# A change to a kernel

A Trainium2 kernel in raw Bass. Each change is traced through the code before it is run; then its result is given, and at the end why.

## The inputs

From the reference program:

~~~python
kernel_name = 'mk_adj_resnorm_d2_adj_r2_29b0ca'
~~~

The reference program's inputs, by name, type and shape:

~~~text
x: float32 [4096, 128]
adj: float32 [4096, 4096]
L0_gnn_W: float32 [128, 128]
L0_gnn_a: float32 [4, 64]
L1_gnn_x2: float32 [4096, 128]
L1_gnn_eps1: float32 [1]
L1_gnn_eps2: float32 [1]
L1_gnn_W1: float32 [3, 128, 128]
L1_gnn_b1: float32 [3, 128]
L1_gnn_W2: float32 [3, 128, 128]
L1_gnn_b2: float32 [3, 128]
L1_gnn_Wm: float32 [128, 256]
L1_gnn_bm: float32 [128]
~~~

## The kernel

This version passes the check below.

~~~python
from contextlib import ExitStack
import concourse.bass as bass
from concourse import mybir
F32 = mybir.dt.float32
F16 = mybir.dt.float16
F8 = mybir.dt.float8e4
U8 = mybir.dt.uint8
I32 = mybir.dt.int32
ALU = mybir.AluOpType
ACT = mybir.ActivationFunctionType
X = mybir.AxisListType.X
RMAX = bass.bass_isa.ReduceOp.max
P = 128
Q = 32
NB = P // Q
K = 4
FP8_ONE = 56.0
STEP_GAIN = 2.0 ** 60
SPLIT = 2.0 ** 11
HP_TOP = 2.0 ** 13
Y_GAIN = 2.0 ** 10
RING = 4
ACT_STEPS = 10
SLOPE = 0.2
LN_EPS = 1e-5
def gat_gin_resnorm_kernel(nc, x, adj, w, a, x2, eps1, eps2, w1, b1, w2, b2, wm, bm, out):
    N, F = x.shape
    H, FH = a.shape[0], a.shape[1] // 2
    NT = N // P
    NC = NT // K
    CH = K * P
    JB = N // NB
    G = FH + 1
    HB = 4 * G
    ACC = H * HB + H * 2 * G
    BANK0 = 3 * HB
    L = w1.shape[0]
    with ExitStack() as ctx:
        def sb(name, shape, dt):
            return ctx.enter_context(nc.sbuf_tensor(name, shape, dt))
        def sem(name):
            return ctx.enter_context(nc.semaphore(name))
        s_dram = nc.dram_tensor("s_rows", [H, N], F32).ap()
        xs = sb("xs", [P, NT, F], F32)
        gat = sb("gat", [P, NT, F], F32)
        hv = sb("hv", [P, NT, H, HB], F16)
        rows = sb("rows", [P, 2, NB, JB], F32)
        mask = sb("mask", [P, 2, NB * JB], U8)
        maskT = sb("maskT", [P, 2, NC, CH], I32)
        ring = sb("ring", [P, RING, H, CH], I32)
        s_all = sb("s_all", [P, 2, H, CH], F32)
        sums = sb("sums", [P, K, ACC], F32)
        ident = sb("ident", [P, P], F32)
        wext = sb("wext", [P, F + 2 * H], F32)
        ds = sb("ds", [P, NT, 2 * H], F32)
        dneg = sb("dneg", [P, NT, H], F32)
        dbig = sb("dbig", [P, NT, H], F32)
        uw = sb("uw", [P, 2, NT, H], F32)
        top = sb("top", [P, H + 1], F32)
        topall = sb("topall", [P, H + 1], F32)
        hscale = sb("hscale", [P, 1], F32)
        rden = sb("rden", [P, K, H], F32)
        x2top = sb("x2top", [P, 4], F32)
        wt = sb("wt", [P, 2 * L + 2, P], F32)
        bias = sb("bias", [P, 2 * L], F32)
        bm_all = sb("bm_all", [P, F], F32)
        gain = sb("gain", [P, 2], F32)
        eps_all = sb("eps_all", [P, 2], F32)
        mean = sb("mean", [P, NT], F32)
        var = sb("var", [P, NT], F32)
        std = sb("std", [P, NT], F32)
        rstd = sb("rstd", [P, NT], F32)
        ps = ctx.enter_context(nc.psum_tensor("ps", [P, 8, 512], F32))
        flat_ring = ring[:].rearrange("p r h i -> p (r h i)").bitcast(F32)
        xT = flat_ring[:, 0:N]
        wraw = flat_ring[:, N:N + (2 * L + 2) * P].rearrange("p (l n) -> p l n", n=P)
        t_a = flat_ring[:, 0:NT * F].rearrange("p (t f) -> p t f", f=F)
        t_b = flat_ring[:, NT * F:2 * NT * F].rearrange("p (t f) -> p t f", f=F)
        s_rows = s_all[:].rearrange("p r h i -> p (r h i)")[0:H, :]
        flat_sums = sums[:].rearrange("p t n -> p (t n)")
        part = flat_sums[:, 0:2 * NT * G].rearrange("p (r t g) -> p r t g", r=2, g=G)
        a_all = flat_sums[:, 2 * NT * G:2 * NT * G + H * 2 * FH].rearrange("p (h f) -> p h f", h=H)
        vz = flat_sums[:, ACC * K - 2 * NT * H:ACC * K].rearrange("p (q t h) -> p q t h", q=2, h=H)
        yx = hv[:].rearrange("p t h n -> p (t h n)")[:, 0:4 * NT * F].rearrange(
            "p (q t f) -> p q t f", q=4, f=F)
        hid = s_all[:].rearrange("p r h i -> p (r h) i")
        res = flat_sums[:, 0:3 * K * F].rearrange("p (r k f) -> p r k f", r=3, f=F)
        ring8 = ring[:].rearrange("p r h i -> p (r h i)").bitcast(U8).rearrange(
            "p (r h i k) -> p r h i k", r=RING, h=H, k=K)
        ringf8 = ring[:].rearrange("p r h i -> p (r h i)").bitcast(F8).rearrange(
            "p (r h i k) -> p r h i k", r=RING, h=H, k=K)
        maskTf8 = maskT[:].rearrange("p r c i -> p (r c i)").bitcast(F8).rearrange(
            "p (r c i k) -> p r c i k", r=2, c=NC, k=K)
        x_v = x.rearrange("(b c w k) f -> b w c (k f)", b=NB, c=NC, w=Q)
        x2_v = x2.rearrange("(b c w k) f -> b w c (k f)", b=NB, c=NC, w=Q)
        out_v = out.rearrange("(b c w k) f -> c b w (k f)", b=NB, c=NC, w=Q)
        adj_v = adj.rearrange("(B c w k) (b j) -> c k b w B j", B=NB, c=NC, w=Q, b=NB)
        s_v = s_dram.rearrange("h (c i) -> c h i", i=CH)
        x_landed = sem("x_landed")
        w_landed = sem("w_landed")
        gin_w_landed = sem("gin_w_landed")
        x2_landed = sem("x2_landed")
        adj_landed = [sem(f"adj_landed{r}") for r in range(2)]
        s_stored = sem("s_stored")
        s_landed = [sem(f"s_landed{r}") for r in range(2)]
        out_stored = sem("out_stored")
        ident_zero = sem("ident_zero")
        ident_ready = sem("ident_ready")
        topall_ready = sem("topall_ready")
        wext_ready = sem("wext_ready")
        pe_pro = sem("pe_pro")
        act_pro = sem("act_pro")
        dve_pro = sem("dve_pro")
        chain = sem("chain")
        vz_ready = sem("vz_ready")
        uw_ready = sem("uw_ready")
        exp_ready = sem("exp_ready")
        part_ready = sem("part_ready")
        first_ready = sem("first_ready")
        rest_ready = sem("rest_ready")
        second_ready = sem("second_ready")
        masked = sem("masked")
        turned = sem("turned")
        act_steps = sem("act_steps")
        dve_steps = sem("dve_steps")
        b_ready = sem("b_ready")
        b_used = sem("b_used")
        acc_done = sem("acc_done")
        act_evac = sem("act_evac")
        dve_evac = sem("dve_evac")
        g_chain = sem("g_chain")
        den_ready = sem("den_ready")
        rden_ready = sem("rden_ready")
        combined = sem("combined")
        neg_ready = sem("neg_ready")
        elu_exp = sem("elu_exp")
        cent_ready = sem("cent_ready")
        sq_ready = sem("sq_ready")
        var_ready = sem("var_ready")
        std_ready = sem("std_ready")
        y_ready = sem("y_ready")
        y_first = sem("y_first")
        y_second = sem("y_second")
        x2_top = sem("x2_top")
        x2_topall = sem("x2_topall")
        x2_scale = sem("x2_scale")
        x2_first = sem("x2_first")
        x2_second = sem("x2_second")
        gin_done = sem("gin_done")
        hid_ready = sem("hid_ready")
        mlp_done = sem("mlp_done")
        merged = sem("merged")
        sum_ready = sem("sum_ready")
        o_sq = sem("o_sq")
        o_var = sem("o_var")
        o_std = sem("o_std")
        o_ready = sem("o_ready")
        passed = sem("passed")
        def wait(eng, s, value):
            if not isinstance(value, int) or value > 0:
                eng.wait_ge(s, value)
        def wait_apart(eng, counts):
            for q, v in counts:
                wait(eng, q, v)
            eng.sem_inc(passed, 1)
        def attention_chunks(eng, chunk):
            chunk(0, 0)
            chunk(1, 1)
            with eng.Fori(0, (NC - 2) // 2) as i:
                chunk(i * 2 + 2, 0)
                chunk(i * 2 + 3, 1)
        steps = [(k, h) for k in range(K) for h in range(H)]
        act_share, dve_share = steps[:ACT_STEPS], steps[ACT_STEPS:]
        block = ctx.enter_context(nc.Block())
        @block.sync
        def _(sp):
            sp.dma_start(wext[:, 0:F], w).then_inc(w_landed, 16)
            sp.dma_start(a_all, a.partition_broadcast(P)).then_inc(w_landed, 16)
            for b in range(NB):
                sp.dma_start(xs[b * Q:(b + 1) * Q, :, :].rearrange("p (c k) f -> p c (k f)", k=K),
                             x_v[b]).then_inc(x_landed, 16)
            def load_chunk(n, c):
                for t in range(K):
                    wait(sp, masked, n * K + t - 1)
                    for b in range(NB):
                        sp.dma_start(rows[b * Q:(b + 1) * Q, t % 2, :, :],
                                     adj_v[c, t, b]).then_inc(adj_landed[t % 2], 16)
            for l in range(L):
                sp.dma_start(wraw[:, l, :], w1[l]).then_inc(gin_w_landed, 16)
                sp.dma_start(wraw[:, L + l, :], w2[l]).then_inc(gin_w_landed, 16)
            sp.dma_start(wraw[:, 2 * L:2 * L + 2, :],
                         wm.rearrange("o (q i) -> o q i", q=2)).then_inc(gin_w_landed, 16)
            with nc.allow_non_contiguous_dma("a bias per partition"):
                sp.dma_start(bias[:, 0:L], b1.rearrange("l f -> f l")).then_inc(gin_w_landed, 16)
                sp.dma_start(bias[:, L:2 * L], b2.rearrange("l f -> f l")).then_inc(gin_w_landed, 16)
            sp.dma_start(bm_all[:], bm.partition_broadcast(P)).then_inc(gin_w_landed, 16)
            sp.dma_start(eps_all[:, 0:1], eps1.partition_broadcast(P)).then_inc(gin_w_landed, 16)
            sp.dma_start(eps_all[:, 1:2], eps2.partition_broadcast(P)).then_inc(gin_w_landed, 16)
            load_chunk(0, 0)
            with sp.Fori(1, NC) as n:
                load_chunk(n, n)
            with sp.Fori(0, NC) as n:
                load_chunk(n + NC, n)
        @block.gpsimd
        def _(pool):
            pool.memset(ident[:], 0.0).then_inc(ident_zero, 1)
            pool.wait_ge(ident_zero, 1)
            pool.affine_select(out=ident[:], in_=ident[:], compare_op=ALU.not_equal, fill=1.0, base=0,
                               pattern=[[-1, P]], channel_multiplier=1).then_inc(ident_ready, 1)
            pool.wait_ge(dve_pro, NC + NC)
            pool.dma_start(s_dram, s_rows).then_inc(s_stored, 16)
            pool.wait_ge(dve_pro, NC + NC + 1)
            pool.partition_all_reduce(topall[:], top[:], P, RMAX).then_inc(topall_ready, 1)
            pool.wait_ge(s_stored, 16)
            for n in range(2):
                pool.dma_start(s_all[:, n, :, :], s_v[n].partition_broadcast(P)).then_inc(s_landed[n], 16)
            def load_s(n, par):
                pool.wait_ge(act_steps, (n - 1) * NC)
                pool.wait_ge(dve_steps, (n - 1) * NC)
                pool.dma_start(s_all[:, par, :, :],
                               s_v[n].partition_broadcast(P)).then_inc(s_landed[par], 16)
            def combine(n, last=False):
                o = sums[:].rearrange("p t n -> p t n")
                full = o[:, :, 0:H * HB].rearrange("p t (h q g) -> p t h q g", h=H, q=4)
                az = o[:, :, H * HB:ACC].rearrange("p t (h q g) -> p t h q g", h=H, q=2)
                base = n * 4
                pool.wait_ge(act_evac, n * K + K)
                pool.wait_ge(dve_evac, n * K + K)
                for t in range(K):
                    last = pool.tensor_tensor(full[:, t, :, 2:4, :], az[:, t, :, :, :],
                                              full[:, t, :, 2:4, :], ALU.subtract)
                last.then_inc(g_chain, 1)
                wait_apart(pool, [(g_chain, base + 1)])
                for t in range(K):
                    last = pool.tensor_scalar(full[:, t, :, 1:4:2, :], full[:, t, :, 1:4:2, :],
                                              1.0 / SPLIT, None, ALU.mult)
                last.then_inc(g_chain, 1)
                pool.wait_ge(g_chain, base + 2)
                for t in range(K):
                    last = pool.tensor_tensor(full[:, t, :, 0:4:2, :], full[:, t, :, 0:4:2, :],
                                              full[:, t, :, 1:4:2, :], ALU.add)
                last.then_inc(g_chain, 1)
                pool.wait_ge(g_chain, base + 3)
                for q in range(2):
                    last = pool.tensor_tensor(
                        full[:, :, :, 2 * q, :], full[:, :, :, 2 * q, :],
                        uw[:, q, bass.ds(n * K, K), :].unsqueeze(3).to_broadcast([P, K, H, G]), ALU.mult)
                last.then_inc(g_chain, 1)
                pool.wait_ge(g_chain, base + 4)
                pool.tensor_tensor(full[:, :, :, 0, :], full[:, :, :, 0, :], full[:, :, :, 2, :],
                                   ALU.add).then_inc(den_ready, 1)
                pool.wait_ge(den_ready, n + 1)
                pool.wait_ge(rden_ready, n + 1)
                pool.tensor_tensor(
                    gat[:, bass.ds(n * K, K), :].rearrange("p t (h g) -> p t h g", h=H),
                    full[:, :, :, 0, 0:FH],
                    rden[:].unsqueeze(3).to_broadcast([P, K, H, FH]), ALU.mult).then_inc(combined, 1)
            pool.wait_ge(uw_ready, 2)
            combine(0)
            load_s(2, 0)
            combine(1)
            load_s(3, 1)
            with pool.Fori(0, (NC - 4) // 2) as i:
                combine(i * 2 + 2)
                load_s(i * 2 + 4, 0)
                combine(i * 2 + 3)
                load_s(i * 2 + 5, 1)
            combine(NC - 2)
            combine(NC - 1)
            pool.wait_ge(b_used, NC * NC)
            for b in range(NB):
                pool.dma_start(t_b[b * Q:(b + 1) * Q, :, :].rearrange("p (c k) f -> p c (k f)", k=K),
                               x2_v[b]).then_inc(x2_landed, 16)
            pool.wait_ge(x2_top, 1)
            pool.partition_all_reduce(x2top[:, 1:2], x2top[:, 0:1], P, RMAX).then_inc(x2_topall, 1)
            with pool.Fori(0, NC) as n:
                pool.wait_ge(o_ready, n + 1)
                for b in range(NB):
                    pool.dma_start(out_v[n, b],
                                   res[b * Q:(b + 1) * Q, 2, :, :].rearrange("p k f -> p (k f)")
                                   ).then_inc(out_stored, 16)
                pool.wait_ge(out_stored, (n + 1) * 16 * NB)
        @block.tensor
        def _(pe):
            pe.wait_ge(ident_ready, 1)
            pe.wait_ge(x_landed, 16 * NB)
            for g in range(NC):
                for k in range(K):
                    last = pe.transpose(ps[:, g, k * P:(k + 1) * P], xs[:, g * K + k, :], ident[:])
                last.then_inc(pe_pro, 1)
            pe.wait_ge(wext_ready, 1)
            for g in range(NC):
                pe.wait_ge(act_pro, g + 1)
                if g >= 4:
                    pe.wait_ge(act_pro, NC + g - 4 + 1)
                    pe.wait_ge(dve_pro, g - 4 + 1)
                if g == 0:
                    pe.wait_ge(act_pro, NC)
                for half in range(2):
                    bank = 2 * (g % 4) + half
                    for k in range(2):
                        t = g * K + 2 * half + k
                        last = pe.matmul(ps[:, bank, k * 256:k * 256 + F + 2 * H], xT[:, t * P:(t + 1) * P],
                                         wext[:], start=(k == 0), stop=(k == 1), skip_group_check=True)
                last.then_inc(pe_pro, 1)
            pe.wait_ge(act_pro, 2 * NC)
            pe.wait_ge(dve_pro, NC)
            for g in range(NC):
                pe.matmul(ps[0:H, g, :], wext[:, F + H:F + 2 * H], xT[:, g * CH:(g + 1) * CH],
                          start=True, stop=True).then_inc(pe_pro, 1)
            pe.wait_ge(gin_w_landed, 16 * (2 * L + 6))
            pe.wait_ge(dve_pro, 2 * NC)
            for j in range(2 * L + 2):
                last = pe.transpose(ps[:, j // 4, (j % 4) * P:(j % 4 + 1) * P], wraw[:, j, :], ident[:])
            last.then_inc(pe_pro, 1)
            pe.wait_ge(second_ready, 2 * H)
            pe.wait_ge(act_pro, 2 * NC + 1)
            def attend(n, par):
                for c in range(NC):
                    m = n * NC + c
                    wait_apart(pe, [(b_ready, m + 1)])
                    for t in range(K):
                        if c == 0:
                            wait_apart(pe, [(act_evac, n * K + (t + 1 - K)),
                                            (dve_evac, n * K + (t + 1 - K))])
                        for k in range(K):
                            cols = slice(t * P, (t + 1) * P)
                            for h in range(H):
                                bank, at = (2 * t, h * HB) if h < 3 else (2 * t + 1, 0)
                                mm = pe.matmul(ps[:, bank, at:at + HB], ringf8[:, c % RING, h, cols, k],
                                               hv[:, c * K + k, h, :],
                                               start=(c == 0 and k == 0 and h in (0, 3)),
                                               stop=(c == NC - 1 and k == K - 1), skip_group_check=True)
                            if t == K - 1 and k == K - 1:
                                mm.then_inc(b_used, 1)
                            mm = pe.matmul(ps[:, 2 * t + 1, HB:HB + H * 2 * G], maskTf8[:, par, c, cols, k],
                                           hv[:, c * K + k, :, 2 * G:4 * G],
                                           start=False, stop=(c == NC - 1 and k == K - 1),
                                           skip_group_check=True)
                        if c == NC - 1:
                            mm.then_inc(acc_done, 1)
            attention_chunks(pe, attend)
            def layers(n):
                def layer(l):
                    for q in range(2):
                        pe.wait_ge(hid_ready, n * (2 * L + 2) + 2 * l + q + 1)
                        pe.matmul(ps[:, 4 + q, :], wt[:, q * L + l, :], hid[:, 2 * q + l % 2, :],
                                  start=True, stop=True).then_inc(mlp_done, 1)
                def merge():
                    pe.wait_ge(hid_ready, n * (2 * L + 2) + 2 * L + 2)
                    wait(pe, sum_ready, n)
                    for k in range(K):
                        for q in range(2):
                            mm = pe.matmul(ps[:, 6, k * F:(k + 1) * F],
                                           hid[:, 2 * q + L % 2, k * P:(k + 1) * P], wt[:, 2 * L + q, :],
                                           start=(k == 0 and q == 0), stop=(q == 1), skip_group_check=True)
                    mm.then_inc(merged, 1)
                return [lambda l=l: layer(l) for l in range(L)] + [merge]
            def gather(n, par, before):
                work = layers(before) if before is not None else []
                wait_apart(pe, [(turned, n * K + (NC * K + K))])
                for c in range(NC):
                    if c == 0:
                        wait_apart(pe, [(hid_ready, n * (2 * L + 2) + (2 - 2 * (2 * L + 2)))])
                    for k in range(K):
                        for q in range(4):
                            mm = pe.matmul(ps[:, 2 * par + q // 2, :], yx[:, q, c * K + k, :],
                                           maskTf8[:, par, c, :, k],
                                           start=(c == 0 and k == 0 and q % 2 == 0),
                                           stop=(c == NC - 1 and k == K - 1 and q % 2 == 1))
                    if c == NC - 1:
                        mm.then_inc(gin_done, 1)
                    if work and c % 2 == 1:
                        work.pop(0)()
            pe.wait_ge(y_second, 1)
            pe.wait_ge(x2_second, 1)
            pe.wait_ge(act_evac, NC * K)
            pe.wait_ge(dve_evac, NC * K)
            gather(0, 0, None)
            gather(1, 1, 0)
            with pe.Fori(0, (NC - 2) // 2) as i:
                gather(i * 2 + 2, 0, i * 2 + 1)
                gather(i * 2 + 3, 1, i * 2 + 2)
            for step in layers(NC - 1):
                step()
        @block.scalar
        def _(act):
            for g in range(NC):
                act.wait_ge(pe_pro, g + 1)
                act.activation(xT[:, g * CH:(g + 1) * CH], ps[:, g, :], ACT.Copy).then_inc(act_pro, 1)
            for g in range(NC):
                act.wait_ge(pe_pro, NC + g + 1)
                for half in range(2):
                    t = g * K + 2 * half
                    last = act.activation(
                        gat[:, t:t + 2, :],
                        ps[:, 2 * (g % 4) + half, :].rearrange("p (k n) -> p k n", k=2)[:, :, 0:F], ACT.Copy)
                last.then_inc(act_pro, 1)
            act.wait_ge(exp_ready, 1)
            act.activation(vz[:, 0], ds[:, :, 0:H], ACT.Exp).then_inc(vz_ready, 1)
            act.activation(vz[:, 1], ds[:, :, 0:H], ACT.Exp, scale=SLOPE).then_inc(vz_ready, 1)
            act.wait_ge(exp_ready, 3)
            act.activation(uw[:, 0], uw[:, 0], ACT.Exp).then_inc(uw_ready, 1)
            act.activation(uw[:, 1], uw[:, 1], ACT.Exp, scale=-1.0).then_inc(uw_ready, 1)
            for j in range(2 * H):
                h, q = j // 2, j % 2
                act.wait_ge(part_ready, j + 1)
                act.activation(hv[:, :, h, 2 * q * G:(2 * q + 1) * G], part[:, j % 2],
                               ACT.Copy).then_inc(first_ready, 1)
                act.wait_ge(rest_ready, j + 1)
                act.activation(hv[:, :, h, (2 * q + 1) * G:(2 * q + 2) * G], part[:, j % 2],
                               ACT.Copy, scale=SPLIT).then_inc(second_ready, 1)
            act.wait_ge(pe_pro, 3 * NC + 1)
            act.activation(wt[:].rearrange("p l n -> p (l n)"),
                           ps[:, 0:2, :].rearrange("p b n -> p (b n)"), ACT.Copy).then_inc(act_pro, 1)
            act.wait_ge(act_pro, 2 * NC + 1)
            def evacuate(n):
                wait(act, combined, n)
                for t in range(K):
                    act.wait_ge(acc_done, n * K + (t + 1))
                    act.activation(sums[:, t, 0:BANK0], ps[:, 2 * t, 0:BANK0],
                                   ACT.Copy).then_inc(act_evac, 1)
            def compare(n, par):
                for c in range(NC):
                    m = n * NC + c
                    counts = [(b_used, m + (1 - RING))]
                    if c == 0:
                        counts.append((s_landed[par], (n + (2 - par)) * 8))
                    wait_apart(act, counts)
                    for k, h in act_share:
                        last = act.activation(ringf8[:, c % RING, h, :, k], s_all[:, par, h, :],
                                              ACT.Sigmoid, bias=dbig[:, c * K + k, h:h + 1],
                                              scale=STEP_GAIN, saturate=False)
                    last.then_inc(act_steps, 1)
                    if c == 1 and not (isinstance(n, int) and n == 0):
                        evacuate(n - 1)
            attention_chunks(act, compare)
            evacuate(NC - 1)
            act.wait_ge(neg_ready, 1)
            act.activation(t_a, t_a, ACT.Exp).then_inc(elu_exp, 1)
            act.wait_ge(x2_scale, 1)
            act.activation(yx[:, 2], t_b, ACT.Copy, scale=x2top[:, 2:3]).then_inc(x2_first, 1)
            act.wait_ge(cent_ready, 1)
            act.activation(t_a, xs[:], ACT.Square).then_inc(sq_ready, 1)
            act.wait_ge(var_ready, 1)
            act.activation(std[:], var[:], ACT.Sqrt).then_inc(std_ready, 1)
            act.wait_ge(y_ready, 1)
            act.activation(yx[:, 0], xs[:], ACT.Copy, scale=Y_GAIN).then_inc(y_first, 1)
            def gin_layers(n, par):
                base = n * (2 * L + 2)
                act.wait_ge(gin_done, n + 1)
                for q in range(2):
                    wait(act, merged, n)
                    act.activation(hid[:, 2 * q, :], ps[:, 2 * par + q, :], ACT.Copy,
                                   scale=gain[:, q:q + 1]).then_inc(hid_ready, 1)
                for l in range(L):
                    for q in range(2):
                        act.wait_ge(mlp_done, n * 2 * L + 2 * l + q + 1)
                        act.activation(hid[:, 2 * q + (l + 1) % 2, :], ps[:, 4 + q, :], ACT.Relu,
                                       bias=bias[:, q * L + l:q * L + l + 1]).then_inc(hid_ready, 1)
                act.wait_ge(o_var, n + 1)
                act.activation(std[:, 0:K], var[:, 0:K], ACT.Sqrt).then_inc(o_std, 1)
            gin_layers(0, 0)
            gin_layers(1, 1)
            with act.Fori(0, (NC - 2) // 2) as i:
                gin_layers(i * 2 + 2, 0)
                gin_layers(i * 2 + 3, 1)
        @block.vector
        def _(dve):
            links = [0]
            def link(ins):
                links[0] += 1
                ins.then_inc(chain, 1)
                dve.wait_ge(chain, links[0])
            dve.wait_ge(w_landed, 32)
            wv = wext[:, 0:F].rearrange("p (h f) -> p h f", h=H)
            for q, at in ((1, F), (0, F + H)):
                link(dve.tensor_tensor(part[:, 0, 0:H, 0:FH], wv, a_all[:, :, q * FH:(q + 1) * FH], ALU.mult))
                last = dve.tensor_reduce(wext[:, at:at + H], part[:, 0, 0:H, 0:FH], X, ALU.add)
                if q == 1:
                    link(last)
            last.then_inc(wext_ready, 1)
            for g in range(NC):
                dve.wait_ge(act_pro, NC + g + 1)
                for half in range(2):
                    t = g * K + 2 * half
                    last = dve.tensor_copy(
                        ds[:, t:t + 2, :],
                        ps[:, 2 * (g % 4) + half, :].rearrange("p (k n) -> p k n", k=2)[:, :, F:F + 2 * H])
                last.then_inc(dve_pro, 1)
            for g in range(NC):
                dve.wait_ge(pe_pro, 2 * NC + g + 1)
                dve.tensor_copy(s_rows[:, g * CH:(g + 1) * CH], ps[0:H, g, :]).then_inc(dve_pro, 1)
            dve.wait_ge(dve_pro, NC)
            dve.wait_ge(act_pro, 2 * NC)
            dve.tensor_reduce(top[:, 0:H], ds[:, :, 0:H].rearrange("p t h -> p h t"), X, ALU.max)
            dve.tensor_scalar(dneg[:], ds[:, :, 0:H], -1.0, None, ALU.mult)
            link(dve.tensor_scalar(dbig[:], ds[:, :, 0:H], STEP_GAIN, None, ALU.mult))
            dve.tensor_reduce(top[:, H:H + 1], gat[:].rearrange("p t f -> p (t f)"), X, ALU.max,
                              apply_absolute_value=True).then_inc(dve_pro, 1)
            dve.wait_ge(topall_ready, 1)
            dall = topall[:, 0:H].unsqueeze(1).to_broadcast([P, NT, H])
            link(dve.tensor_tensor(ds[:, :, H:2 * H], ds[:, :, H:2 * H], dall, ALU.add))
            dve.tensor_tensor(ds[:, :, 0:H], ds[:, :, 0:H], dall, ALU.subtract).then_inc(exp_ready, 1)
            dve.tensor_scalar(uw[:, 0], ds[:, :, H:2 * H], 1.0 - SLOPE, 0.0, ALU.mult,
                              ALU.min).then_inc(exp_ready, 1)
            dve.tensor_scalar(uw[:, 1], ds[:, :, H:2 * H], 1.0 - SLOPE, 0.0, ALU.mult,
                              ALU.max).then_inc(exp_ready, 1)
            link(dve.tensor_scalar(topall[:, H:H + 1], topall[:, H:H + 1], 1e-30, None, ALU.max))
            link(dve.reciprocal(hscale[:], topall[:, H:H + 1]))
            link(dve.tensor_scalar(gat[:], gat[:], hscale[:, 0:1], None, ALU.mult))
            dve.wait_ge(vz_ready, 2)
            link(dve.tensor_scalar(vz.rearrange("p q t h -> p (q t h)"),
                                   vz.rearrange("p q t h -> p (q t h)"), HP_TOP, None, ALU.mult))
            for j in range(2 * H):
                h, q = j // 2, j % 2
                wait(dve, second_ready, j - 1)
                dve.tensor_copy(part[:, j % 2, :, FH], vz[:, q, :, h])
                dve.tensor_tensor(part[:, j % 2, :, 0:FH], gat[:, :, h * FH:(h + 1) * FH],
                                  vz[:, q, :, h:h + 1].to_broadcast([P, NT, FH]),
                                  ALU.mult).then_inc(part_ready, 1)
                dve.wait_ge(part_ready, j + 1)
                dve.wait_ge(first_ready, j + 1)
                dve.tensor_tensor(part[:, j % 2], part[:, j % 2], hv[:, :, h, 2 * q * G:(2 * q + 1) * G],
                                  ALU.subtract).then_inc(rest_ready, 1)
            def turn(n, par, t):
                s = n * K + t
                dve.wait_ge(adj_landed[t % 2], (n * 2 + (t // 2 + 1)) * 16 * NB)
                wait(dve, turned, s - 1)
                dve.tensor_scalar(mask[:, t % 2, :], rows[:, t % 2, :, :].rearrange("p b j -> p (b j)"),
                                  0.0, FP8_ONE, ALU.is_gt, ALU.mult).then_inc(masked, 1)
                dve.wait_ge(masked, s + 1)
                dve.transpose(
                    maskT[:, par, :, t * P:(t + 1) * P].rearrange("p c (b i) -> p b c i", b=NB),
                    mask[:, t % 2, :].bitcast(I32).rearrange("p (b c w) -> p b c w", b=NB, w=Q)
                ).then_inc(turned, 1)
            for t in range(K):
                turn(0, 0, t)
            def evacuate(n):
                wait(dve, combined, n)
                for t in range(K):
                    dve.wait_ge(acc_done, n * K + (t + 1))
                    dve.tensor_copy(sums[:, t, BANK0:ACC], ps[:, 2 * t + 1, 0:ACC - BANK0]).then_inc(dve_evac, 1)
            def reciprocals(n):
                dve.wait_ge(den_ready, n + 1)
                dve.reciprocal(rden[:], sums[:, :, 0:H * HB].rearrange("p t (h n) -> p t h n", h=H)[:, :, :, FH]
                               ).then_inc(rden_ready, 1)
            def mask_group(n, par, c):
                m = n * NC + c
                dve.wait_ge(act_steps, m + 1)
                dve.wait_ge(dve_steps, m + 1)
                dve.tensor_tensor(ring[:, c % RING], ring[:, c % RING],
                                  maskT[:, par, c:c + 1, :].to_broadcast([P, H, CH]),
                                  ALU.bitwise_and).then_inc(b_ready, 1)
            def compare(n, par):
                first = isinstance(n, int) and n == 0
                for c in range(NC):
                    m = n * NC + c
                    wait(dve, b_used, m + (1 - RING))
                    if c == 0:
                        dve.wait_ge(s_landed[par], (n + (2 - par)) * 8)
                        dve.wait_ge(turned, n * K + K)
                    for k, h in dve_share:
                        last = dve.tensor_scalar(ring8[:, c % RING, h, :, k], s_all[:, par, h, :],
                                                 dneg[:, c * K + k, h:h + 1], FP8_ONE, ALU.is_gt, ALU.mult)
                    last.then_inc(dve_steps, 1)
                    if c > 0:
                        mask_group(n, par, c - 1)
                    if c == 1 and not first:
                        evacuate(n - 1)
                    if c == 4 and not first:
                        reciprocals(n - 1)
                    if c % 2 == 1:
                        if c == 1:
                            wait(dve, acc_done, n * K)
                        turn(n + 1, 1 - par, c // 2)
                mask_group(n, par, NC - 1)
            dve.wait_ge(act_pro, 2 * NC + 1)
            attention_chunks(dve, compare)
            evacuate(NC - 1)
            reciprocals(NC - 1)
            am = topall[:, H:H + 1]
            dve.wait_ge(combined, NC)
            dve.wait_ge(b_used, NC * NC)
            dve.tensor_scalar(t_a, gat[:], am, 0.0, ALU.mult, ALU.min).then_inc(neg_ready, 1)
            link(dve.tensor_scalar(gat[:], gat[:], am, 0.0, ALU.mult, ALU.max))
            link(dve.tensor_tensor(xs[:], xs[:], gat[:], ALU.add))
            dve.wait_ge(x2_landed, 16 * NB)
            dve.tensor_reduce(x2top[:, 0:1], t_b.rearrange("p t f -> p (t f)"), X, ALU.max,
                              apply_absolute_value=True).then_inc(x2_top, 1)
            dve.wait_ge(elu_exp, 1)
            link(dve.scalar_tensor_tensor(out=xs[:], in0=t_a, scalar=-1.0, in1=xs[:],
                                          op0=ALU.add, op1=ALU.add))
            dve.wait_ge(x2_topall, 1)
            link(dve.tensor_scalar(x2top[:, 1:2], x2top[:, 1:2], 1e-30, None, ALU.max))
            link(dve.tensor_scalar(x2top[:, 3:4], x2top[:, 1:2], 1.0 / HP_TOP, None, ALU.mult))
            dve.reciprocal(x2top[:, 2:3], x2top[:, 3:4]).then_inc(x2_scale, 1)
            link(dve.tensor_reduce(mean[:], xs[:], X, ALU.add))
            link(dve.tensor_scalar(mean[:], mean[:], 1.0 / F, None, ALU.mult))
            dve.tensor_tensor(xs[:], xs[:], mean[:].unsqueeze(2).to_broadcast([P, NT, F]),
                              ALU.subtract).then_inc(cent_ready, 1)
            dve.wait_ge(x2_first, 1)
            dve.scalar_tensor_tensor(out=yx[:, 3], in0=t_b, scalar=x2top[:, 2:3], in1=yx[:, 2],
                                     op0=ALU.mult, op1=ALU.subtract).then_inc(x2_second, 1)
            dve.wait_ge(sq_ready, 1)
            link(dve.tensor_reduce(var[:], t_a, X, ALU.add))
            dve.tensor_scalar(var[:], var[:], 1.0 / F, LN_EPS, ALU.mult, ALU.add).then_inc(var_ready, 1)
            dve.wait_ge(std_ready, 1)
            link(dve.reciprocal(rstd[:], std[:]))
            dve.tensor_tensor(xs[:], xs[:], rstd[:].unsqueeze(2).to_broadcast([P, NT, F]),
                              ALU.mult).then_inc(y_ready, 1)
            dve.wait_ge(gin_w_landed, 16 * (2 * L + 6))
            dve.tensor_scalar(gain[:, 0:1], eps_all[:, 0:1], 2.0, 1.0 / Y_GAIN, ALU.add, ALU.mult)
            dve.tensor_scalar(gain[:, 1:2], eps_all[:, 1:2], 2.0, x2top[:, 3:4], ALU.add, ALU.mult)
            dve.wait_ge(y_ready, 1)
            dve.wait_ge(y_first, 1)
            dve.scalar_tensor_tensor(out=yx[:, 1], in0=xs[:], scalar=Y_GAIN, in1=yx[:, 0],
                                     op0=ALU.mult, op1=ALU.subtract).then_inc(y_second, 1)
            link(dve.tensor_tensor(xs[:], xs[:], bm_all[:].unsqueeze(1).to_broadcast([P, NT, F]), ALU.add))
            def finish(n):
                cen, sq, o = res[:, 0], res[:, 1], res[:, 2]
                at = n * 5
                base = links[0]
                wait(dve, o_ready, n)
                dve.wait_ge(merged, n + 1)
                dve.tensor_tensor(cen, ps[:, 6, :].rearrange("p (k f) -> p k f", k=K),
                                  xs[:, bass.ds(n * K, K), :], ALU.add).then_inc(sum_ready, 1)
                dve.wait_ge(sum_ready, n + 1)
                dve.tensor_reduce(mean[:, 0:K], cen, X, ALU.add).then_inc(chain, 1)
                dve.wait_ge(chain, at + (base + 1))
                dve.tensor_scalar(mean[:, 0:K], mean[:, 0:K], 1.0 / F, None, ALU.mult).then_inc(chain, 1)
                dve.wait_ge(chain, at + (base + 2))
                dve.tensor_tensor(cen, cen, mean[:, 0:K].unsqueeze(2).to_broadcast([P, K, F]),
                                  ALU.subtract).then_inc(chain, 1)
                dve.wait_ge(chain, at + (base + 3))
                dve.tensor_tensor(sq, cen, cen, ALU.mult).then_inc(chain, 1)
                dve.wait_ge(chain, at + (base + 4))
                dve.tensor_reduce(var[:, 0:K], sq, X, ALU.add).then_inc(o_sq, 1)
                dve.wait_ge(o_sq, n + 1)
                dve.tensor_scalar(var[:, 0:K], var[:, 0:K], 1.0 / F, LN_EPS, ALU.mult,
                                  ALU.add).then_inc(o_var, 1)
                dve.wait_ge(o_std, n + 1)
                dve.reciprocal(rstd[:, 0:K], std[:, 0:K]).then_inc(chain, 1)
                dve.wait_ge(chain, at + (base + 5))
                wait(dve, out_stored, n * (16 * NB))
                dve.tensor_tensor(o, cen, rstd[:, 0:K].unsqueeze(2).to_broadcast([P, K, F]),
                                  ALU.mult).then_inc(o_ready, 1)
            def gin_chunk(n, par):
                wait(dve, gin_done, n)
                if not (isinstance(n, int) and n == NC - 1):
                    for t in range(K):
                        turn(n + (NC + 1), 1 - par, t)
                if not (isinstance(n, int) and n == 0):
                    finish(n - 1)
            gin_chunk(0, 0)
            gin_chunk(1, 1)
            with dve.Fori(0, (NC - 4) // 2) as i:
                gin_chunk(i * 2 + 2, 0)
                gin_chunk(i * 2 + 3, 1)
            gin_chunk(NC - 2, 0)
            gin_chunk(NC - 1, 1)
            finish(NC - 1)
_INS = ['x', 'adj', 'L0_gnn_W', 'L0_gnn_a', 'L1_gnn_x2', 'L1_gnn_eps1', 'L1_gnn_eps2', 'L1_gnn_W1',
        'L1_gnn_b1', 'L1_gnn_W2', 'L1_gnn_b2', 'L1_gnn_Wm', 'L1_gnn_bm']
_OUTS = [((4096, 128), 'float32')]
def kernel(**inputs):
    import numpy as _np
    import concourse.bacc as _bacc
    from concourse import mybir as _mybir
    from concourse.bass_utils import run_bass_kernel_spmd as _run
    nc = _bacc.Bacc("TRN2", target_bir_lowering=False, num_devices=1)
    arrays, args = {}, []
    for name in _INS:
        a = _np.ascontiguousarray(inputs[name])
        arrays[f"in_{name}_dram"] = a
        args.append(nc.dram_tensor(f"in_{name}_dram", a.shape, _mybir.dt.from_np(a.dtype), kind="ExternalInput").ap())
    for i, (shape, dtype) in enumerate(_OUTS):
        dt = _mybir.dt.from_np(_np.dtype(dtype))
        args.append(nc.dram_tensor(f"out_{i}_dram", shape, dt, kind="ExternalOutput").ap())
    gat_gin_resnorm_kernel(nc, *args)
    r = _run(nc, [arrays], core_ids=[0])
    got = tuple(r.results[0][f"out_{i}_dram"] for i in range(len(_OUTS)))
    return got[0]
~~~

## The check

Each version is built for the chip and then run in the instruction-level simulator with its race detector on. The run must end, and the outputs must be finite and agree with the reference within bounds. A version can fail by a data race, a semaphore race, a deadlock, NaN or inf, wrong values, a read of memory that it has not written, or a refusal by the build. The simulator fills memory that was never written with NaN and refuses most reads of bytes that still belong to an earlier tile.

## Change 1, to the kernel above

~~~diff
--- before.py
+++ after.py
@@ -182,20 +182,9 @@
             def load_chunk(n, c):
                 for t in range(K):
                     wait(sp, masked, n * K + t - 1)
-                    for b in range(NB):
+                    for b in (0, 2, 1, 3):
                         sp.dma_start(rows[b * Q:(b + 1) * Q, t % 2, :, :],
                                      adj_v[c, t, b]).then_inc(adj_landed[t % 2], 16)
-            for l in range(L):
-                sp.dma_start(wraw[:, l, :], w1[l]).then_inc(gin_w_landed, 16)
-                sp.dma_start(wraw[:, L + l, :], w2[l]).then_inc(gin_w_landed, 16)
-            sp.dma_start(wraw[:, 2 * L:2 * L + 2, :],
-                         wm.rearrange("o (q i) -> o q i", q=2)).then_inc(gin_w_landed, 16)
-            with nc.allow_non_contiguous_dma("a bias per partition"):
-                sp.dma_start(bias[:, 0:L], b1.rearrange("l f -> f l")).then_inc(gin_w_landed, 16)
-                sp.dma_start(bias[:, L:2 * L], b2.rearrange("l f -> f l")).then_inc(gin_w_landed, 16)
-            sp.dma_start(bm_all[:], bm.partition_broadcast(P)).then_inc(gin_w_landed, 16)
-            sp.dma_start(eps_all[:, 0:1], eps1.partition_broadcast(P)).then_inc(gin_w_landed, 16)
-            sp.dma_start(eps_all[:, 1:2], eps2.partition_broadcast(P)).then_inc(gin_w_landed, 16)
             load_chunk(0, 0)
             with sp.Fori(1, NC) as n:
                 load_chunk(n, n)
~~~

### Trace

1. The diff has one hunk, inside `block.sync`.
 - Part a: in `load_chunk` the loop over `b` runs in the order 0, 2, 1, 3. It touches `rows[b*Q:(b+1)*Q, t%2]`, `adj_v[c, t, b]` and `adj_landed[t%2]`.
 - Part b: the loads of `w1[l]` and `w2[l]` into `wraw[:, l]` and `wraw[:, L+l]` go, each with +16 on `gin_w_landed`.
 - Part c: the load of `wm` into `wraw[:, 2L:2L+2]` goes, with its +16.
 - Part d: the loads of `bias` (two), `bm_all` (one) and `eps_all` (two) go, each with its +16.

2. Sizes. The output is (4096, 128), so N = 4096 and F = 128. NT = 32, NC = 8, CH = 512, JB = 1024. `ps[:, 0:2, :]` holds 1024 columns and is copied to `wt` of (2L+2)*128 columns, so L = 3. The merge product writes `k*F` over K = 4 in one 512-column bank, which agrees with F = 128.

3. Part a: does the new order break a count or share bytes? The set {0, 2, 1, 3} is the same four bands. b=0 writes partitions 0-31, b=2 writes 64-95, b=1 writes 32-63, b=3 writes 96-127. No two DMAs overlap, so their completion order does not matter. Each t adds 4*16 = 64 to `adj_landed[t%2]`.

4. First trips of part a. t=0 and t=1 have `wait(sp, masked, -1)` and `wait(sp, masked, 0)`, and both are skipped because the value is not above 0. t=2 waits `masked >= 1`, t=3 waits `masked >= 2`. Vector's `turn(0,0,0)` waits `adj_landed[0] >= (0 + 1)*64 = 64`, which needs all four bands. Could the t=2 DMAs on the same semaphore fill that count early? They are issued only after `masked` reaches 1, which is the completion of the mask that follows that wait. So exactly four DMAs are in flight at that wait, and 64 means that they landed.

5. Middle and last trips of part a. For n=1, t=0 waits `masked >= 3`: that is the mask of step s=2, the last reader of slot 0. For s = n*K+t the refill waits s-1, which is the completion of the mask of step s-2, the previous user of slot t%2. In the second pass the argument is n+NC, so its last step is s = 15*4+3 = 63, which waits 62. The `turn` side waits (15*2+2)*64 = 2048 on slot 1, and 16 chunks with two odd t each add 16*2*64 = 2048. The reorder leaves this intact.

6. Part b to d: who else increments `gin_w_landed`? The removed lines were 2L in the loop, one for `wm`, two for `bias`, one for `bm_all`, two for `eps_all`: 2L+6 = 12 DMAs, 192 in all. This agrees with the constant `16 * (2 * L + 6)`. In the remaining code `gin_w_landed` occurs at `sem("gin_w_landed")` and in two waits, on Tensor and on Vector. `w_landed` is another semaphore, raised by `wext` and `a_all` only. The increments left number 0, and the value stays 0.

7. The removed block contained no wait on the sync queue, so no order is lost with it. `load_chunk(0, 0)` simply comes sooner, after the `xs` loads. Its destination `rows` is its own tensor with no earlier user, so the earlier start collides with nothing.

8. Does Tensor reach its wait? It waits `ident_ready`, `x_landed >= 64` (four `xs` DMAs stay), then makes 8 groups of transposes, pe_pro = 8. Scalar copies each group to `xT`, act_pro = 8. `wext_ready` comes from Vector after `w_landed >= 32`, still fed by two DMAs. The products of 8 groups follow, pe_pro = 16, interleaved with act_pro up to 16 and dve_pro up to 8. Then the `wext[:, F+H:]` products make pe_pro = 24 = 3*NC. The next line is `pe.wait_ge(gin_w_landed, 16 * (2 * L + 6))`, that is >= 192, against 0. Tensor stops there, before `pe.transpose(..., wraw[:, j, :], ident[:])`.

9. Is the never-written `wraw` read before that stop? Its readers are those transposes alone, behind the wait. `wt` is written by Scalar only after `act.wait_ge(pe_pro, 3 * NC + 1)` = 25. `bias`, `bm_all` and `eps_all` are read in the GIN part: Vector's reads sit behind its own `gin_w_landed` wait and Scalar's `bias` reads behind `gin_done` and `mlp_done` from Tensor. None of the unwritten bytes can be read before the stop.

10. Could anything outside Tensor release it? Scalar runs the exponentials and the eight `hv` splits with Vector, and `second_ready` reaches 8. It then waits `pe_pro >= 25`, with the value at 24. Only Tensor raises `pe_pro`.

11. Vector runs `turn(0, 0, t)` for t = 0..3, so masked = 4 and turned = 4. Then `dve.wait_ge(act_pro, 2 * NC + 1)` needs 17, and act_pro is 16 because Scalar's `wt` copy has not run. Vector stops.

12. The sync queue gets through n=1, t=0 (masked >= 3) and t=1 (masked >= 4), then waits `masked >= 5` for ever. In `combine(0)`, after `uw_ready >= 2`, the pool queue waits `act_evac >= 4` from Scalar, which stays 0. All five queues stand still, each on a semaphore that only a stopped queue raises, or that nobody raises.

13. Does any race arise among the accesses that do run? xT and `wraw` are disjoint regions of `flat_ring`, and the `wraw` writers are gone, so conflicts over the ring only shrink. The pool's `s_dram` store waits dve_pro >= 16 and the `s_all` loads wait `s_stored >= 16`, both unchanged. The early `rows` DMAs are covered by steps 4 and 5.

14. Build legality. The DMA shapes of `load_chunk` are unchanged, with only the index order differing. Unused input tensors and a `gin_w_landed` with waits but no increments are new oddities at build time. If the build traces semaphores, it would report this same wait that cannot be met.

15. Weighing. The reorder is harmless. The removal takes all 192 counts from a semaphore on which Tensor waits unconditionally before attention starts, and it holds on every schedule. The missing data would also be a fault of unwritten memory, but those reads lie behind the same wait and are never reached. The forecast is a hang, with Tensor held at `gin_w_landed >= 192`.

Verdict before the run: it deadlocks (chance of passing: 1 in 100).

### Result

The version deadlocked.

~~~text
DeadlockException: Deadlock detected!
simulate(): machine quiescent with 6 timeline(s) still parked — deadlock:
  The program has branches, so an instruction said to be still to come may never run.
  Core 0: PE is stuck at I-677 (EventSemaphore, just before kernel.py:303): gin_w_landed (Sem102) is 0 and must be >= 192. Nothing found on this core adds to it.
  Core 0: PL is stuck at I-292 (EventSemaphore, just before kernel.py:219): act_evac (Sem132) is 0 and must be >= 4. ACT I-4297 (Activation, kernel.py:410) would add 1, but comes 112 instructions after I-4176, where ACT is stuck; 15 more instructions would add to it.
  Core 0: SP is stuck at I-5929 (FusedRegOps, just before kernel.py:186): masked (Sem125) is 4 and must be >= 5. DVE I-4955 (TensorScalarPtr, kernel.py:519) would add 1, but comes 16 instructions after I-4937, where DVE is stuck; 35 more instructions would add to it.
  Core 0: ACT is stuck at I-4176 (Activation, kernel.py:403): pe_pro (Sem114) is 24 and must be >= 25. PE I-685 (Matmult, kernel.py:303) would add 1, but comes 8 instructions after I-677, where PE is stuck.
  Core 0: DVE is stuck at I-4937 (EventSemaphore, just before kernel.py:553): act_pro (Sem115) is 16 and must be >= 17. ACT I-4176 (Activation, kernel.py:403) would add 1, but ACT is stuck at it.
~~~

## Why change 1 failed

Another version passed the same check. Against the failing version:

~~~diff
--- before.py
+++ after.py
@@ -185,6 +185,17 @@
                     for b in (0, 2, 1, 3):
                         sp.dma_start(rows[b * Q:(b + 1) * Q, t % 2, :, :],
                                      adj_v[c, t, b]).then_inc(adj_landed[t % 2], 16)
+            for l in range(L):
+                sp.dma_start(wraw[:, l, :], w1[l]).then_inc(gin_w_landed, 16)
+                sp.dma_start(wraw[:, L + l, :], w2[l]).then_inc(gin_w_landed, 16)
+            sp.dma_start(wraw[:, 2 * L:2 * L + 2, :],
+                         wm.rearrange("o (q i) -> o q i", q=2)).then_inc(gin_w_landed, 16)
+            with nc.allow_non_contiguous_dma("a bias per partition"):
+                sp.dma_start(bias[:, 0:L], b1.rearrange("l f -> f l")).then_inc(gin_w_landed, 16)
+                sp.dma_start(bias[:, L:2 * L], b2.rearrange("l f -> f l")).then_inc(gin_w_landed, 16)
+            sp.dma_start(bm_all[:], bm.partition_broadcast(P)).then_inc(gin_w_landed, 16)
+            sp.dma_start(eps_all[:, 0:1], eps1.partition_broadcast(P)).then_inc(gin_w_landed, 16)
+            sp.dma_start(eps_all[:, 1:2], eps2.partition_broadcast(P)).then_inc(gin_w_landed, 16)
             load_chunk(0, 0)
             with sp.Fori(1, NC) as n:
                 load_chunk(n, n)
~~~

The deleted block held every DMA that raised `gin_w_landed`. Per DMA 16, and 2L + 1 + 2 + 1 + 2 = 2L + 6 = 12 DMAs for L = 3, so 192 was lost and the semaphore stays 0. Tensor still runs `pe.wait_ge(gin_w_landed, 16 * (2 * L + 6))`, ahead of the `wraw` transposes. The message puts PE at I-677 with 0 against 192 and nothing found that adds to it.

The others follow. The eight `s` products leave `pe_pro` at 24, so Scalar's `wt` copy waits for 25. `act_pro` stays 16, so Vector stops before `attention_chunks` needing 17. `masked` stays 4 after `turn(0, 0, t)`, so sync stops at 5. Pool's `combine(0)` waits for `act_evac` 4.

The repair's restored block brings back the 192 and also the weights, bias, `bm_all` and `eps_all`, so it is a cure. Lowering the wait alone would let `wraw` be read unwritten (not run). The passing version keeps the band order `(0, 2, 1, 3)`.

The rule comes from the code and the message: a wait needs increments that reach its value. The Trainium skill's "Debugging Trainium Hangs" lists unsatisfiable semaphore waits as a hang cause, so a chip would hang too (not run).

The trace in hindsight. The forecast was right, and by the real cause. Step 6 decided it: 6 + 1 + 2 + 1 + 2 = 12 DMAs, 192, no other source. Step 8 placed PE at that wait with `pe_pro` 24; steps 10 to 12 gave 24 against 25, 16 against 17, 4 against 5 and 0 against 4, all as in the message. Step 14 left open whether the build would report the wait; it did not, since the simulator found the deadlock. The message counts six timelines parked and prints five. Steps 3 to 5, which cleared the band order, are supported by the passing version, which keeps it.

To carry over. When a change deletes a block of DMAs, add up the increments that go with it and look for every wait on that semaphore on other engines; a wait whose count no remaining line can reach stops its queue on every schedule.
